# A change to a kernel

A Trainium2 kernel in raw Bass. Each change is traced through the code before it is run; then its result is given, and at the end why.

## The inputs

From the reference program:

~~~python
kernel_name = 'mk_seq_postln_d1_jaxref_r8_310f0e'
~~~

The reference program's inputs, by name, type and shape:

~~~text
L0_attn_x: float32 [16, 512, 128]
L0_attn_Wq: float32 [128, 128]
L0_attn_Wk: float32 [128, 128]
L0_attn_Wv: float32 [128, 128]
L0_attn_Wo: float32 [128, 128]
L0_attn_G1: float32 [128, 8]
L0_attn_G2: float32 [8, 128]
L0_attn_gamma: float32 [128]
L0_attn_beta: float32 [128]
L0_attn_theta: float32 [16, 1, 8]
L0_ffn_router_w: float32 [8, 128]
L0_ffn_rg: float32 [8, 128, 512]
L0_ffn_ru: float32 [8, 128, 512]
L0_ffn_rd: float32 [8, 512, 128]
L0_ffn_sg: float32 [128, 1024]
L0_ffn_su: float32 [128, 1024]
L0_ffn_sd: float32 [1024, 128]
~~~

## The kernel

This version passes the check below. Parts that the changes do not touch are left out, as marked.

~~~python
import concourse.bass as bass
from concourse import mybir
from contextlib import ExitStack
f32 = mybir.dt.float32
f32r = mybir.dt.float32r
bf16 = mybir.dt.bfloat16
i32 = mybir.dt.int32
u32 = mybir.dt.uint32
ALU = mybir.AluOpType
ACT = mybir.ActivationFunctionType
AX = mybir.AxisListType
P = 128
D = 128
B, S = 16, 512
NC = S // P
T = 64
NS = S // T - 1
H, HD = 16, 8
# ... lines 19 to 29 stand in the diff
EPS = 1e-5
EPS_RMS = 2.0 ** -23
# ... lines 32 to 35 left out
def build(nc, x, wqk, wvg, g1t, g2, wo, gamma, beta, theta, rwt, rg, ru, rd, sg, su, sd, out):
    x_v = x.rearrange("b (c p) d -> b p c d", p=P)
    out_v = out.rearrange("b (c p) d -> b p c d", p=P)
    ctx = ExitStack()
    with ctx:
        def sb(name, shape, dt=f32):
            return ctx.enter_context(nc.sbuf_tensor(name, shape, dt))
# ... lines 43 to 51 stand in the diff
        ones = sb("ones", [P, P], bf16)
        headmask = sb("headmask", [P, 2, 64])
# ... lines 54 to 60 left out
        empty = sb("empty", [P, CT * RW])
        zeros = sb("zeros", [P, D])
# ... lines 63 to 79 left out
        QT = sb("QT", [P, 2, 2, 2, 2 * P])
        KT = sb("KT", [P, 2, 2, S])
        QM = sb("QM", [P, 2, 2, 2, 2, 4, P])
        Kt = sb("Kt", [P, 2, NC, 256])
        VP = sb("VP", [P, 2, NC, 512])
# ... lines 85 to 87 left out
        th = sb("th", [P, 2, S])
        y2 = sb("y2", [P, NC, D])
        pos_n = y2[:].rearrange("p c d -> p (c d)")
        wv = sb("wv", [P, NC, D])
        s1 = sb("s1", [P, NC, D])
        before_f, g1t_s, g2_s = wv[:, 0], s1[0:8, 0], s1[0:8, 1]
        x1 = sb("x1", [P, 2, NC, RW])
        x1T = sb("x1T", [P, S])
        st = sb("st", [P, NC, 6])
# ... lines 97 to 111 left out
        slotv = sb("slotv", [P, NC, 8])
        pick = sb("pick", [P, 2 * NC, 8])
# ... lines 114 to 122 stand in the diff
        sf = sb("sf", [P, 2, S])
        xs = empty[:, 0:2 * S].rearrange("p (i c d) -> p i c d", i=2, c=NC)
        def flat(t):
            axes = "abcdef"[:len(t.shape) - 1]
            return t[:].rearrange(f"p {' '.join(axes)} -> p ({' '.join(axes)})")
        xg = flat(QM)[:, 0:2 * CT * RW].rearrange("p (e j d) -> p e j d", e=2, j=CT)
        ye = flat(VP)[:, 0:2 * CT * D].rearrange("p (e j d) -> p e j d", e=2, j=CT)
        wraw = flat(QT).rearrange("p (e g n) -> p e g n", e=2, g=2)
        wd = flat(KT)[:, 0:2 * FR].rearrange("p (e f d) -> p e f d", e=2, f=FR // P)
# ... lines 132 to 153 stand in the diff
        EB = [EB2[:, 0], EB2[:, 1], GB, UB]
        ld_w = sem("weights_loaded"); ld_q = sem("wqk_loaded"); ld_g = sem("wv_g1_g2_loaded"); ld_t = sem("theta_loaded"); z_vp = sem("values_cleared"); z_qm = sem("q_by_head_cleared"); ld_x = sem("x_loaded"); c_pool = sem("pool_constants"); c_id = sem("identity")
        c_dve = sem("dve_constants"); c_sin = sem("table_ready"); c_g = sem("g1g2_product"); c_warm = sem("act_table_warm")
        pe_xT = sem("x_transposed")
        pe_qk = sem("qk_projected")
        pe_vg = sem("vg_projected")
        pe_kt = sem("k_by_token")
        pe_E = sem("energies")
        pe_S = sem("state_summed")
        pe_av0 = sem("first_block_out")
        pe_av = sem("attention_out")
        pe_wo = sem("wo_projected")
        pe_x1T = sem("x1_transposed")
        pe_lg = sem("logits")
        pe_gt = sem("shared_gate")
        pe_up = sem("shared_up")
        pe_dn = sem("shared_down")
        a_x1h = sem("x1hi_ready"); v_x1l = sem("x1lo_ready"); a_sf = sem("shared_silu"); v_h = sem("shared_hidden"); v_xs = sem("shared_added")
        pe_pos = sem("positions")
        a_xhi = sem("xhi_ready"); a_silu = sem("silu_ready"); a_v = sem("v_ready"); a_th = sem("gate_ready")
        a_kt = sem("kt_ready"); a_out = sem("out_copied"); a_x1T = sem("x1T_ready"); a_tw = sem("route_tanh")
# ... lines 175 to 195 stand in the diff
                eng.wait_ge(s, value)
        def last(n):
            return min(n, B - 1)
        def within(b, lo, hi):
            return lo <= b <= hi
# ... lines 201 to 203 left out
        def shared_turn(b):
            if 2 <= b < FIRST_LATE + 2:
# ... lines 206 to 208 left out
        def no_ffn(b):
            return FIRST_LATE + 2 <= b < B
        def position_bank(b):
            if no_ffn(b):
                return GB[:, 0:8 * NC]
            return SBK[:, P:P + 8 * NC]
        def stage2(eng, step):
            for e in range(E):
                step(e, e % 2)
# ... lines 218 to 225 stand in the diff
            sp.dma_start(xin[:, 0], x_v[0]).then_inc(ld_x, 16)
            sp.dma_start(sq[:, 0], wqk).then_inc(ld_q, 16)
            sp.dma_start(theta_s[:], theta).then_inc(ld_t, 16)
            for dst, src in [(g1t_s, g1t), (g2_s, g2), (sq[:, 1, 0:D], wvg)]:
                sp.dma_start(dst, src).then_inc(ld_g, 16)
            for dst, src in [(bet[:], beta.rearrange("(o d) -> o d", o=1).broadcast_to([P, D])), (wo_s[:], wo), (rwt_s[:], rwt),
                             (gam[:], gamma.rearrange("(o d) -> o d", o=1).broadcast_to([P, D]))]:
                sp.dma_start(dst, src).then_inc(ld_w, 16)
            sp.wait_ge(ld_x, 16)
            sp.dma_start(xin[:, 1], x_v[1]).then_inc(ld_x, 16)
            sp.dma_start(sraw[0], sg).then_inc(s_ld, 16)
            sp.dma_start(sraw[1], su).then_inc(s_ld, 16)
# ... lines 238 to 244 stand in the diff
                sp.dma_start(wd[:, par], rd[e].rearrange("(f p) d -> p f d", p=P)).then_inc(e_ld, 16)
# ... lines 246 to 255 stand in the diff
                    need(sp, g_xb, b + 1)
# ... lines 257 to 267 stand in the diff
                    keep_sum(shared_turn(b - 1))
                if within(b, -1, 14):
# ... lines 270 to 273 left out
                    for g2 in (0, 1):
                        for h in range(8):
                            rows = slice(16 * h, 16 * h + 16)
                            sp.dma_start(QM[rows, 1 - par, g2, :, :, h % 4].rearrange("p t c n -> p (t c) n"),
                                         QT[rows, 1 - par, g2].rearrange("p t (c n) -> p (t c) n", c=2)).then_inc(g_qm[g2], 16)
                if b == B:
                    sp.wait_ge(pe_av, 4 * B)
                    load_weights(0, 0)
# ... lines 282 to 292 stand in the diff
            sp.wait_ge(e_ldx, 16)
            load_rows(1, 1)
            def step(e, par):
                if within(e, 0, E - 2):
                    need(sp, e_ld, 48 * (e + 1))
                    need(sp, e_w, 4 * e)
                    need(sp, e_dn, 3 * e)
                    load_weights(e + 1, 1 - par)
                if within(e, 0, E - 3):
                    need(sp, e_ldx, 16 * (e + 2))
                    need(sp, e_xT, 3 * (e + 1))
# ... lines 304 to 359 stand in the diff
            g.memset(ident[:], 0.0).then_inc(c_id, 1)
            gp.wait_ge(c_id, 1)
            g.affine_select(out=ident[:], in_=ident[:], compare_op=ALU.not_equal, fill=1.0, base=0,
                            pattern=[[-1, P]], channel_multiplier=1).then_inc(c_id, 1)
            g.memset(zeros[:], 0.0).then_inc(c_pool, 1)
# ... lines 365 to 367 left out
            gp.wait_ge(c_pool, 3)
            g.affine_select(out=bits[:], in_=bits[:], compare_op=ALU.is_ge, fill=0.0, base=0,
                            pattern=[[-16, 8]], channel_multiplier=1).then_inc(c_pool, 1)
            gp.wait_ge(c_pool, 4)
# ... lines 372 to 383 left out
            for n, rows in ((13, slice(0, T)), (14, slice(T, P))):
                gp.wait_ge(c_pool, n)
                g.affine_select(out=causal[rows], in_=causal[rows], compare_op=ALU.is_ge, fill=0.0, base=0,
                                pattern=[[1, T]], channel_multiplier=-1).then_inc(c_pool, 1)
            gp.wait_ge(c_pool, 15)
# ... lines 389 to 407 left out
            gp.wait_ge(ld_w, 4 * 16)
            def step(b, par):
# ... lines 410 to 417 left out
                if within(b, -1, 14):
                    need(gp, ld_x, 16 * (f + 1))
                    need(gp, v_ln, 8 * (f - 1))
                    g.tensor_tensor(xb[:, 1 - par], xin[:, 1 - par], bet[:].unsqueeze(1).broadcast_to([P, NC, D]),
                                    ALU.add).then_inc(g_xb, 1)
                if b == 1:
                    gp.wait_ge(s_ld, 48)
                    for i in (0, 1):
                        g.tensor_copy(ws_hi[:, i], sraw[i]).then_inc(s_w, 1)
                        gp.wait_ge(s_w, 2 * i + 1)
                        g.tensor_tensor(ws_lo[:, i], sraw[i], ws_hi[:, i].bitcast(f32), ALU.subtract).then_inc(s_w, 1)
                if b in (0, 1):
                    gp.wait_ge(c_pool, 24)
                    gp.wait_ge(g_qm[1], P * (b + 1))
                    for e in range(b * E // 2, (b + 1) * E // 2):
                        gp.dma_start(xg_r[e], empty[:]).then_inc(g_sc, 16)
                if within(b, 2, B + 1):
                    need(gp, g_sc, P * (b - 1))
# ... lines 436 to 441 stand in the diff
                                             oob_is_err=False).then_inc(g_sc, 16)
            stage1(gp, step)
            gp.wait_ge(pe_vg, 2 * B)
            def split(k, kp):
                for i in (0, 1):
                    need(gp, e_ld, 48 * (k + 1))
                    g.tensor_copy(we_hi[:, kp, i], wraw[:, kp, i]).then_inc(e_w, 1)
                    need(gp, e_w, 4 * k + 2 * i + 1)
# ... lines 450 to 490 stand in the diff
        def _(act):
            a = nc.scalar
            act.wait_ge(c_pool, 1)
            a.activation(warm[:], zeros[:, 0:1], ACT.Silu).then_inc(c_warm, 1)
            def clear(t, count):
                return a.activation(t.rearrange("p (a n) -> p a n", n=P), zeros[:].unsqueeze(1).broadcast_to([P, count // P, P]), ACT.Copy)
# ... lines 497 to 503 left out
            def copy_out(b, c, par):
                need(act, pe_av, 4 * b + c + 1)
                need(act, pe_wo, b - 1)
                a.activation(oT[:, par, P * c:P * (c + 1)], OB[:, P * c:P * (c + 1)], ACT.Copy).then_inc(a_out, 1)
            def values(f, par, i):
                need(act, pe_vg, 2 * f + i + 1)
                need(act, pe_av, 4 * (f - 1))
                for c in (0, 1):
                    src = PB[i][:, 256 * c:256 * c + D].rearrange("p (j i d) -> p j i d", j=4, i=4)
                    a.activation(vp_view(par, 2 * i + c), src, ACT.Copy).then_inc(a_v, 1)
                need(act, v_y, f - 1)
                src = PB[i][:].rearrange("p (c n) -> p c n", c=2)[:, :, D:2 * D]
                dst = th[:, par].rearrange("p (c n) -> p c n", c=NC)[:, 2 * i:2 * i + 2]
                a.activation(dst, src, ACT.Tanh, scale=0.5).then_inc(a_th, 1)
            def shared_silu(b, f, q=None):
                q = shared_turn(b) if q is None else q
                if q is not None:
                    need(act, pe_gt, 8 * q + f + 1)
                    need(act, v_h, 8 * q + f - 1)
                    a.activation(sf[:, f % 2], GB[:], ACT.Silu).then_inc(a_sf, 1)
            def step(b, par):
# ... lines 525 to 551 left out
                if b == -1:
                    clear(flat(QM)[:, 32 * P:64 * P], 32 * P).then_inc(z_qm, 1)
# ... lines 554 to 569 left out
                shared_silu(b, 5)
                if front:
                    for i in (0, 1):
                        need(act, pe_kt, 2 * f + i + 1)
                        need(act, pe_S, NS * (f - 1))
                        a.activation(Kt[:, fp, 2 * i:2 * i + 2], PB[i][:].rearrange("p (c n) -> p c n", c=2),
                                     ACT.Copy).then_inc(a_kt, 1)
                if core:
                    copy_out(b, 2, par)
                shared_silu(b, 6)
                if b == B + 1:
                    for f in TILES_B1:
# ... lines 582 to 588 stand in the diff
                        shared_silu(b, f, EARLY - 1)
            def vp_view(par, c):
                v = VP[:, par, c]
                return bass.AP(tensor=v.tensor, offset=v.offset, ap=[list(v.ap[0]), [128, 4], [40, 4], [1, 8]])
            stage1(act, step)
            def split_late(r, n):
                need(act, m_x1T, n)
                a.activation(x1T[:], PB[1][:], ACT.Copy).then_inc(m_a, 1)
                need(act, m_a, n)
                need(act, pe_up, 8 * r)
                a.activation(xhi[:, 1], x1T[:], ACT.Copy).then_inc(a_x1h, 1)
            def step(e, par):
                def split(k, kp, groups):
                    for i in groups:
                        t0, n = GROUPS[i]
                        need(act, e_xT, 3 * k + i + 1)
                        if i == 0:
                            need(act, e_gu, 12 * (k - 1))
                        a.activation(xgT_hi[:, kp, P * t0:P * (t0 + n)], PB[(3 * kp + i) % 2][:, 0:P * n],
                                     ACT.Copy).then_inc(e_hi, 1)
                def group(n):
                    for f in range(4):
                        k = 12 * e + 4 * n + f
                        need(act, e_gt, k + 1)
# ... lines 613 to 625 stand in the diff
                group(0)
                if within(e, 0, E - 2):
                    split(e + 1, 1 - par, (0, 1))
# ... lines 629 to 679 stand in the diff
            v = nc.vector
            n_c = [0]
            dve.sem_inc(v_pos, 2)
# ... lines 683 to 688 left out
            link(v.tensor_reduce(cosine[:], bits[:], AX.X, ALU.add))
            link(v.tensor_scalar(phase[:, 0:1], cosine[:], 0.25, None, ALU.mult))
# ... lines 691 to 695 left out
            v.tensor_tensor(xlo[:, 0], PB[0][:], xhi[:, 0].bitcast(f32), ALU.subtract).then_inc(v_xlo, 1)
# ... lines 697 to 713 left out
            def turn(f, fp, i):
                dst = QT[:, fp, :, i] if i < 2 else KT[:, fp, i % 2]
# ... lines 716 to 725 left out
            def mask(b, par, c, i):
                if within(b, 0, B - 1):
# ... lines 728 to 732 left out
                    if k < NS:
                        need(dve, pe_S, NS * b + k + 1)
                        need(dve, pe_av, 4 * (b - 1) + (k + 1) // 2 + 1)
                        v.tensor_tensor(SM[:, k], SBK[:, 0:128], headmask[:].rearrange("p t n -> p (t n)"),
                                        ALU.mult).then_inc(v_S, 1)
            def shared_add(par, q):
                if q is not None:
                    need(dve, pe_dn, q + 1)
                    need(dve, xs_free, q + 1)
                    v.tensor_tensor(xs[:, 1 - par], x1[:, 1 - par, :, 0:D],
                                    UB[:].rearrange("p (c d) -> p c d", c=NC), ALU.add).then_inc(v_xs, 1)
            def shared_hidden(b, f, q=None):
                q = shared_turn(b) if q is None else q
                if q is not None:
# ... lines 747 to 751 left out
                    v.tensor_tensor(hs[:, f], sf[:, f % 2], UB[:], ALU.mult).then_inc(v_h, 1)
            def moments(src, dst, n, s_bn, s_ag):
                for c in range(NC):
                    v.bn_stats(st[:, c], src[:, c]).then_inc(s_bn, 1)
                need(dve, s_bn, 4 * n + 4)
                for c in range(NC):
                    v.bn_aggr(dst[:, c], st[:, c]).then_inc(s_ag, 1)
                need(dve, s_ag, 4 * n + 4)
# ... lines 760 to 766 stand in the diff
                v.tensor_scalar(x1[:, buf, :, D], x1[:, buf, :, D], 2.0 * S, None, ALU.add).then_inc(v_tok, 1)
            def step(b, par):
                f, fp = b + 1, 1 - par
                front = within(b, -1, 14)
                back, route = within(b, 1, B), within(b, 2, B + 1)
                R = 9 * (b - 2)
                mask(b, par, 0, 0)
                if within(b, 0, 14):
                    need(dve, a_xhi, f + 1)
                    need(dve, pe_vg, 2 * f)
                    v.tensor_tensor(xlo[:, 0], PB[0][:], xhi[:, 0].bitcast(f32), ALU.subtract).then_inc(v_xlo, 1)
# ... lines 778 to 781 left out
                if q is not None:
                    need(dve, a_x1h, q + 1)
                    v.tensor_tensor(xlo[:, 1], x1T[:], xhi[:, 1].bitcast(f32), ALU.subtract).then_inc(v_x1l, 1)
# ... lines 785 to 827 left out
                if back:
# ... lines 829 to 834 left out
                    for c in range(NC):
                        v.scalar_tensor_tensor(s1[:, c], wv[:, c], rs[:, c:c + 1], xb[:, 1 - par, c], ALU.mult,
                                               ALU.add).then_inc(v_ln, 1)
# ... lines 838 to 844 left out
                if back:
                    need(dve, v_ln, 8 * b)
                    moments(s1, mv2, 2 * (b - 1) + 1, v_bn, v_ag)
                    v.tensor_scalar(vq[:, 0], mv2[:, :, 1], EPS, None, ALU.add).then_inc(v_M2, 1)
# ... lines 849 to 853 left out
                    v.tensor_tensor(vq[:, 1], vq[:, 1], mv2[:, :, 1], ALU.mult).then_inc(v_M2, 1)
                    need(dve, v_M2, 3 * (b - 1) + 3)
                    v.tensor_scalar(vq[:, 1], vq[:, 1], EPS_RMS, None, ALU.add).then_inc(v_ve, 1)
                if route:
                    need(dve, pe_pos, b - 1)
                    posb = position_bank(b).rearrange("p (c e) -> p c e", c=NC)
                    v.tensor_scalar(over[:], posb, float(CAP), FAR, ALU.is_ge, ALU.mult).then_inc(v_P, 1)
                    v.tensor_tensor(slotv[:], posb, eoff[:], ALU.add).then_inc(v_pos, 1)
                if not no_ffn(b):
                    mask(b, par, 3, 1)
# ... lines 864 to 886 stand in the diff
                    scale_x1(b, 1 - par)
                shared_hidden(b, 7)
                if b >= B:
                    for f in (TILES_B[1:], TILES_END)[b - B]:
                        shared_hidden(b, f, EARLY - 1)
                    if b == B + 1:
                        shared_add(par, EARLY - 1)
            stage1(dve, step)
# ... lines 895 to 908 stand in the diff
                        t0, n = GROUPS[i]
                        need(dve, e_hi, 3 * k + i + 1)
                        if i == 0:
                            need(dve, e_gu, 12 * (k - 1))
                        cols = slice(P * t0, P * (t0 + n))
                        v.tensor_tensor(xgT_lo[:, kp, cols], PB[(3 * kp + i) % 2][:, 0:P * n],
                                        xgT_hi[:, kp, cols].bitcast(f32), ALU.subtract).then_inc(e_lo, 1)
                def group(n):
                    hp = (n + par) % 2
                    for f in range(4):
                        k = 12 * e + 4 * n + f
                        w = P * GROUPS[n][1]
                        need(dve, e_silu, k + 1)
                        need(dve, e_gu, k + 1)
                        if f == 0:
# ... lines 924 to 929 stand in the diff
                if within(e, 0, E - 2):
                    split(e + 1, 1 - par, (0, 1))
# ... lines 932 to 962 stand in the diff
                    n = 8 * r + f
                    need(dve, a_sf, n + 1)
                    need(dve, pe_up, n + 1)
                    if f == 0:
                        need(dve, pe_dn, r)
                    v.tensor_tensor(hs[:, f], sf[:, f % 2], (UB[:], EB2[:, 1])[f % 2], ALU.mult).then_inc(v_h, 1)
                def split(n, r):
                    need(dve, a_x1h, r + 1)
# ... lines 971 to 1022 stand in the diff
            t = nc.tensor
            pe.wait_ge(c_id, 2)
            def three(dst, w_hi, w_lo, x_hi, x_lo):
                t.matmul(dst, w_hi, x_hi, start=True, stop=False)
                t.matmul(dst, w_hi, x_lo, start=False, stop=False)
                return t.matmul(dst, w_lo, x_hi, start=False, stop=True)
# ... lines 1029 to 1045 left out
            def step(b, par):
# ... lines 1047 to 1049 left out
                def energies(c):
# ... lines 1051 to 1055 left out
                    for t2 in (0, 1):
                        for s in (0, 1):
                            tok = slice(T * s, T * (s + 1))
                            for r in (0, 1):
                                rows = slice(64 * r, 64 * r + 64)
# ... lines 1061 to 1257 left out
            def step(e, par):
                def turn_rows(k, kp, groups):
                    need(pe, e_ldx, 16 * (k + 1))
                    for i in groups:
                        t0, n = GROUPS[i]
# ... lines 1263 to 1330 left out
def kernel(**inputs):
# ... lines 1332 to 1348 left out
    args = [nc.dram_tensor(k, v.shape, _mybir.dt.from_np(v.dtype), kind="ExternalInput").ap() for k, v in arrays.items()]
    args.append(nc.dram_tensor("out_x", (B, S, D), _mybir.dt.float32, kind="ExternalOutput").ap())
# ... lines 1351 to 1353 left out
~~~

## The check

Each version is built for the chip and then run in the instruction-level simulator with its race detector on. The run must end, and the outputs must be finite and agree with the reference within bounds. A version can fail by a data race, a semaphore race, a deadlock, NaN or inf, wrong values, a read of memory that it has not written, or a refusal by the build. The simulator fills memory that was never written with NaN and refuses most reads of bytes that still belong to an earlier tile. The race detector takes semaphore waits and drains, with what follows from them, as order. Queue order serves between TensorE's matmuls and transposes, except in the row-tile case below; on another engine it does not order a compute instruction's write after an earlier compute instruction's read, whatever the distance. It also counts as data races, when nothing orders them, two engines on one PSUM bank and 32-partition quadrant, reads included; two matmuls from different row tiles of one tiling mode into one bank and quadrant; and two Pool instructions in which different Q7 cores both read or both write the same 16 partitions, the cores being counted from each operand's start partition. A wait on an engine's compute instruction covers its earlier compute instructions. Most reads of SBUF or PSUM bytes last written under another tensor's name are refused, padding included.

## Change 1, to the kernel above

~~~diff
--- before.py
+++ after.py
@@ -19,11 +19,12 @@
 E, FR, FS = 8, 512, 1024
 CAP = int(1.25 * B * S / E)
 SLOTS = E * CAP
-RW = D + 2
+RW = D + 3
 NT = B * S
 NOWHERE = 4.0 * NT
 CT = CAP // P
 LATE = 5
+NB = 6
 FIRST_LATE = B - 1 - LATE
 EARLY = B - LATE
 GROUPS = [(0, 4), (4, 4), (8, 2)]
@@ -43,9 +44,9 @@
         def sem(name):
             return ctx.enter_context(nc.semaphore(name))
         xg_d = nc.dram_tensor("dispatched_rows", [SLOTS, RW], f32, kind="Internal").ap()
-        yd_d = nc.dram_tensor("expert_rows", [2 * NT, D], f32, kind="Internal").ap()
-        x1_d = nc.dram_tensor("x1_rows", [B, P, NC * D], f32, kind="Internal").ap()
-        weight_d = nc.dram_tensor("weights", [B, P, 2 * NC], f32, kind="Internal").ap()
+        sum_d = nc.dram_tensor("summed_rows", [NT, D], f32, kind="Internal").ap()
+        sum_b = sum_d.rearrange("(b p c) d -> b p (c d)", b=B, p=P)
+        x1_d = nc.dram_tensor("x1_rows", [LATE, P, NC * D], f32, kind="Internal").ap()
         ident = sb("ident", [P, P])
         causal = sb("causal", [P, T])
         before = sb("before", [P, P], bf16)
@@ -114,9 +115,7 @@
         slotf = sb("slotf", [P, 2 * NC])
         gap = sb("gap", [P, NC])
         gapr = sb("gapr", [P, NC])
-        tw = sb("tw", [P, NC])
         slot = sb("slot", [P, 2, 2 * NC], i32)
-        wts = sb("wts", [P, 2, 2 * NC])
         ws_hi = sb("ws_hi", [P, 2, FS], f32r)
         ws_lo = sb("ws_lo", [P, 2, FS], f32r)
         sd_s = sb("sd_s", [P, FS // P, D])
@@ -132,22 +131,16 @@
         he = sb("he", [P, 2, FR // P, S])
         sraw = [flat(he)[:, 0:FS], flat(he)[:, FS:2 * FS]]
         hs = flat(he).rearrange("p (f n) -> p f n", n=S)
-        ge = flat(QM)[:, 0:24 * P].rearrange("p (m k c d) -> p m k c d", m=3, k=2, c=NC)
-        xc = flat(QM)[:, 24 * P:36 * P].rearrange("p (m c d) -> p m c d", m=3, c=NC)
-        xo = flat(QM)[:, 36 * P:48 * P].rearrange("p (m c d) -> p m c d", m=3, c=NC)
-        x1t = flat(QM)[:, 48 * P:52 * P].rearrange("p (c d) -> p c d", c=NC)
-        y3 = [y2] + [flat(QM)[:, P * i:P * (i + 4)].rearrange("p (c d) -> p c d", c=NC) for i in (56, 60)]
-        x1a = flat(QM)[:, 52 * P:56 * P].rearrange("p (c d) -> p c d", c=NC)
+        ac = flat(QM)[:, 0:NB * NC * P].rearrange("p (i c d) -> p i c d", i=NB, c=NC)
+        x1t = flat(QM)[:, 60 * P:64 * P].rearrange("p (c d) -> p c d", c=NC)
         expert = sb("expert", [P, 1])
         second = sb("second", [P, CT])
-        goal = sb("goal", [P, CT])
+        share = sb("share", [P, 2, CT])
         goal_i = sb("goal_i", [P, 2, CT], i32)
-        w3 = [wv[:], s1[:], th[:, 0].rearrange("p (c d) -> p c d", c=NC)]
-        mv3 = sb("mv3", [P, 3, NC, 2])
-        minus_mean = sb("minus_mean", [P, 3, NC])
-        rs3 = sb("rs3", [P, 3, NC])
-        shift = sb("shift", [P, 3, NC])
-        wts3 = sb("wts3", [P, 3, 2 * NC])
+        mv3 = sb("mv3", [P, NB, NC, 2])
+        minus_mean = sb("minus_mean", [P, NB, NC])
+        rs3 = sb("rs3", [P, NB, NC])
+        shift = sb("shift", [P, NB, NC])
         EB2 = ctx.enter_context(nc.psum_tensor("energy_banks", [P, 2, 512], f32))
         banks = [ctx.enter_context(nc.psum_tensor(f"bank{i}", [P, 512], f32)) for i in range(6)]
         PB, OB, SBK, GB, UB = banks[0:2], banks[2], banks[3], banks[4], banks[5]
@@ -175,21 +168,21 @@
         v_xlo = sem("xlo_ready"); v_qk = sem("qk_turned"); v_mask = sem("energies_masked"); v_S = sem("state_masked")
         v_y = sem("gated"); v_bn = sem("stats"); v_ag = sem("moments"); v_ve = sem("variance_eps"); v_ln = sem("ln_steps")
         v_x1 = sem("x1_ready"); v_lg = sem("logits_copied"); v_rt = sem("route_steps"); v_M = sem("choices_ready")
-        v_gap = sem("gap_ready"); v_slot = sem("slots_ready"); v_pos = sem("positions_read"); v_wts = sem("weights_ready")
+        v_gap = sem("gap_ready"); v_slot = sem("slots_ready"); v_pos = sem("positions_read")
         v_e0 = sem("first_expert_noted"); v_tok = sem("tokens_noted")
         v_M2 = sem("mean_square_steps"); v_P = sem("slot_steps")
         g_xb = sem("x_beta"); g_r1 = sem("rstd1"); g_r2 = sem("rstd2")
         g_sc = sem("rows_dispatched")
         g_qm = (sem("q_by_head_first"), sem("q_by_head_second"))
-        sp_x1 = sem("sums_stored"); sp_rt = sem("route_stored"); xs_free = sem("sums_kept"); rt_free = sem("route_kept")
+        sp_x1 = sem("sums_stored"); xs_free = sem("sums_kept")
         e_ld = sem("expert_weights_loaded"); e_ldx = sem("expert_rows_loaded"); e_xT = sem("e_transposed"); e_gt = sem("e_gate"); e_gu = sem("e_up"); e_dn = sem("e_down")
         e_hi = sem("e_xhi"); e_lo = sem("e_xlo"); e_silu = sem("e_silu"); e_h = sem("e_hidden"); e_y = sem("e_copied")
         e_w = sem("e_weights_split"); s_ld = sem("shared_loaded"); s_w = sem("shared_split")
-        y_fill = sem("expert_rows_cleared"); e_ix = sem("e_goal_steps"); e_goal = sem("e_goals")
+        e_ix = sem("e_goal_steps"); e_goal = sem("e_goals")
         e_sc = (sem("e_scattered_even"), sem("e_scattered_odd"))
-        m_ld = [sem(f"m_loaded{i}") for i in range(3)]; m_st = [sem(f"m_stored{i}") for i in range(3)]
-        m_x1 = sem("m_x1_loaded"); m_x1a = sem("m_x1_to_add_loaded"); m_x1T = sem("m_x1_transposed"); m_a = sem("m_x1T_ready")
-        m_z = sem("m_sums"); m_s = sem("m_shift"); m_w1 = sem("m_weighted"); m_w = sem("m_first_sums"); sp_x1b = sem("x1_stored")
+        m_ld = [sem(f"m_loaded{i}") for i in range(NB)]; m_st = [sem(f"m_stored{i}") for i in range(NB)]
+        m_x1 = sem("m_x1_loaded"); m_x1T = sem("m_x1_transposed"); m_a = sem("m_x1T_ready")
+        m_s = sem("m_shift"); sp_x1b = sem("x1_stored")
         m_bn = sem("m_stats"); m_ag = sem("m_moments"); m_ve = sem("m_variance_eps"); m_r = sem("m_rstd"); m_o = sem("m_normed")
         def need(eng, s, value):
             if value > 0:
@@ -218,8 +211,15 @@
         def stage3(eng, group):
             for g in range(6):
                 group(g)
-        def sums_of(g):
-            return {0: (0, 1), 5: (-1, 0)}.get(g, (-1, 0, 1))
+        def late(i):
+            return B - 1 if i == LATE - 1 else FIRST_LATE + i
+        EARLY_SUMS = [m for m in range(B) if m not in [late(i) for i in range(LATE)]]
+        JOBS = [[(m, False) for m in EARLY_SUMS[0:2]]]
+        for g in range(1, LATE):
+            JOBS.append([(late(g - 1), True)] + [(m, False) for m in EARLY_SUMS[3 * g - 1:3 * g + 2]])
+        JOBS.append([(late(LATE - 1), True)])
+        FIRST_JOB = [sum(len(x) for x in JOBS[:g]) for g in range(LATE + 1)]
+        ALL_JOBS = [j for x in JOBS for j in x]
         block = ctx.enter_context(nc.Block())
         @block.sync
         def _(sp):
@@ -238,7 +238,6 @@
             sp.dma_start(sd_s[:], sd.rearrange("(f p) d -> p f d", p=P)).then_inc(s_ld, 16)
             sp.wait_ge(c_pool, 1)
             sp.sem_inc(xs_free, 2)
-            sp.sem_inc(rt_free, 2)
             def load_weights(e, par):
                 sp.dma_start(wraw[:, par, 0], rg[e]).then_inc(e_ld, 16)
                 sp.dma_start(wraw[:, par, 1], ru[e]).then_inc(e_ld, 16)
@@ -246,10 +245,7 @@
             def load_rows(e, par):
                 sp.dma_start(xg[:, par], xg_r[e]).then_inc(e_ldx, 16)
             xg_r = xg_d.rearrange("(e p j) d -> e p j d", e=E, p=P)
-            fill_r = yd_d.rearrange("(b p j) d -> b p j d", b=B, p=P)
             def step(b, par):
-                if within(b, 0, B - 1):
-                    sp.dma_start(fill_r[b], zeros[:].unsqueeze(1).broadcast_to([P, 2 * NT // (B * P), D])).then_inc(y_fill, 16)
                 if within(b, 0, 13):
                     need(sp, ld_x, 16 * (b + 2))
                     need(sp, pe_xT, b + 1)
@@ -257,11 +253,13 @@
                     sp.dma_start(xin[:, par], x_v[b + 2]).then_inc(ld_x, 16)
                 if (FIRST_LATE + 2 <= b < B or b == B + 1):
                     need(sp, v_x1, 4 * (b - 1))
-                    sp.dma_start(x1_d[b - 2].rearrange("p (c d) -> p c d", c=NC), x1[:, par, :, 0:D]).then_inc(sp_x1b, 16)
-                    need(sp, sp_x1b, 16 * min(b - 2 - FIRST_LATE + 1, LATE))
+                    n = min(b - 2 - FIRST_LATE + 1, LATE)
+                    for dst in (sum_b[b - 2], x1_d[n - 1]):
+                        sp.dma_start(dst.rearrange("p (c d) -> p c d", c=NC), x1[:, par, :, 0:D]).then_inc(sp_x1b, 16)
+                    need(sp, sp_x1b, 32 * n)
                 def keep_sum(q):
                     need(sp, v_xs, q + 1)
-                    sp.dma_start(x1_d[b - 3], xs[:, 1 - par].rearrange("p c d -> p (c d)")).then_inc(sp_x1, 16)
+                    sp.dma_start(sum_b[b - 3], xs[:, 1 - par].rearrange("p c d -> p (c d)")).then_inc(sp_x1, 16)
                     need(sp, sp_x1, 16 * (q + 1))
                     sp.sem_inc(xs_free, 1)
                 if shared_turn(b - 1) is not None:
@@ -282,11 +280,6 @@
                 if b == B + 1:
                     sp.wait_ge(g_sc, P * (B + 1))
                     load_rows(0, 0)
-                if within(b, 2, B + 1):
-                    need(sp, v_wts, b - 1)
-                    sp.dma_start(weight_d[b - 2], wts[:, par]).then_inc(sp_rt, 16)
-                    need(sp, sp_rt, 16 * (b - 1))
-                    sp.sem_inc(rt_free, 1)
                 if b == B + 1:
                     keep_sum(EARLY - 1)
             stage1(sp, step)
@@ -304,56 +297,32 @@
                     need(sp, e_goal, e + 1)
                     load_rows(e + 2, par)
             stage2(sp, step)
-            ge_r = yd_d.rearrange("(m p c) d -> m p (c d)", p=P, c=NC)
-            def load_batch(m, i):
-                if m != B - 1:
-                    sp.dma_start(xc[:, i].rearrange("p c d -> p (c d)"), x1_d[m]).then_inc(m_ld[i], 16)
-                for k in (0, 1):
-                    sp.dma_start(ge[:, i, k].rearrange("p c d -> p (c d)"), ge_r[m + k * B]).then_inc(m_ld[i], 16)
-                sp.dma_start(wts3[:, i], weight_d[m]).then_inc(m_ld[i], 16)
-            def load_x1(dst, r, s):
-                sp.dma_start(dst.rearrange("p c d -> p (c d)"), x1_d[r]).then_inc(s, 16)
+            def load_x1(n):
+                need(sp, m_x1T, n - 1)
+                sp.dma_start(x1t.rearrange("p c d -> p (c d)"), x1_d[n - 1]).then_inc(m_x1, 16)
+            def load_sums(n):
+                if n < B:
+                    need(sp, m_st[n % NB], 16 * (n // NB))
+                    sp.dma_start(ac[:, n % NB].rearrange("p c d -> p (c d)"), sum_b[ALL_JOBS[n][0]]).then_inc(m_ld[n % NB], 16)
             sp.wait_ge(e_goal, E)
             sp.wait_ge(e_xT, 3 * E)
-            load_x1(x1t, FIRST_LATE, m_x1)
-            load_x1(x1a, FIRST_LATE, m_x1a)
-            sp.wait_ge(m_x1T, 1)
-            load_x1(x1t, FIRST_LATE + 1, m_x1)
+            load_x1(1)
+            load_x1(2)
             sp.wait_ge(e_sc[0], 16 * CT * E // 2)
             sp.wait_ge(e_sc[1], 16 * CT * E // 2)
-            for i in range(3):
-                sp.sem_inc(m_st[i], 16)
-            load_batch(B - 2, 0)
-            load_batch(0, 1)
+            for n in range(NB):
+                load_sums(n)
             def group(g):
-                q = EARLY + g
-                def late(i):
-                    return B - 1 if i == LATE - 1 else FIRST_LATE + i
                 if within(g, 1, LATE - 2):
-                    need(sp, m_x1T, g + 1)
-                    load_x1(x1t, late(g + 1), m_x1)
-                for j in range(3 if within(g, 0, 4) else 2):
-                    n = 3 * g + j
-                    def load_next():
-                        if within(n, 0, B - 3):
-                            need(sp, m_z, 4 * n)
-                            load_batch(n + 1 if n < B - 3 else B - 1, (j + 2) % 3)
-                    if g < 4 or j > 0:
-                        load_next()
-                    if j == 0 and within(g, 1, 4):
-                        need(sp, v_xs, q)
-                        sp.dma_start(x1_d[late(g - 1)], xs[:, 0].rearrange("p c d -> p (c d)")).then_inc(sp_x1, 16)
-                        load_x1(x1a, late(g), m_x1a)
-                        need(sp, sp_x1, 16 * q)
-                    if g == 4 and j == 0:
-                        load_next()
-                    if within(n, 1, B):
-                        need(sp, m_o, 4 * n + 4)
-                        m = n - 2 if 1 < n < B else {1: B - 2, B: B - 1}[n]
-                        sp.dma_start(out_v[m], xo[:, (j + 2) % 3]).then_inc(m_st[(j + 2) % 3], 16)
+                    load_x1(g + 2)
+                for k, (m, is_late) in enumerate(JOBS[g]):
+                    n = FIRST_JOB[g] + k
+                    need(sp, m_o, 4 * (n + 1))
+                    sp.dma_start(out_v[m], ac[:, n % NB]).then_inc(m_st[n % NB], 16)
+                    load_sums(n + NB)
             stage3(sp, group)
-            for i, n in enumerate((6, 5, 5)):
-                sp.wait_ge(m_st[i], 16 * (n + 1))
+            for i in range(NB):
+                sp.wait_ge(m_st[i], 16 * len(range(i, B, NB)))
         @block.gpsimd
         def _(gp):
             g = nc.gpsimd
@@ -436,6 +405,7 @@
                     need(gp, v_slot, b - 1)
                     need(gp, v_e0, b - 1)
                     need(gp, v_tok, b - 1)
+                    need(gp, a_tw, b - 1)
                     for j in range(2 * NC):
                         g.indirect_dma_start(out=xg_d, out_offset=bass.IndirectOffsetOnAxis(ap=slot[:, par, j:j + 1], axis=0),
                                              in_=x1[:, par, j % NC, :], in_offset=None, bounds_check=SLOTS - 1,
@@ -450,41 +420,27 @@
                     g.tensor_tensor(we_lo[:, kp, i], wraw[:, kp, i], we_hi[:, kp, i].bitcast(f32),
                                     ALU.subtract).then_inc(e_w, 1)
             split(0, 0)
-            gp.wait_ge(y_fill, 16 * B)
+            gp.wait_ge(sp_x1, 16 * EARLY)
+            gp.wait_ge(sp_x1b, 32 * LATE)
             def step(e, par):
                 if within(e, 0, E - 2):
                     split(e + 1, 1 - par)
                 need(gp, e_goal, e + 1)
+                need(gp, e_sc[1 - par], 8 * CT * (e + par))
                 for n, (t0, cnt) in enumerate(GROUPS):
                     need(gp, e_y, 3 * e + n + 1)
                     for t in range(t0, t0 + cnt):
-                        g.indirect_dma_start(out=yd_d, out_offset=bass.IndirectOffsetOnAxis(ap=goal_i[:, par, t:t + 1], axis=0),
-                                             in_=ye[:, par, t, :], in_offset=None, bounds_check=2 * NT - 1,
-                                             oob_is_err=False).then_inc(e_sc[par], 16)
+                        g.indirect_dma_start(out=sum_d, out_offset=bass.IndirectOffsetOnAxis(ap=goal_i[:, par, t:t + 1], axis=0),
+                                             in_=ye[:, par, t, :], in_offset=None, bounds_check=NT - 1,
+                                             oob_is_err=False, compute_op=ALU.add).then_inc(e_sc[par], 16)
             stage2(gp, step)
             def group(g):
-                def first_sum(j):
-                    m, i = 3 * g + j, j % 3
-                    final = m == B - 1
-                    need(gp, m_ld[i], 64 * (g + (0 if j < 0 else 1 if j < 3 else 2)) - (16 if final else 0))
-                    need(gp, m_z, 4 * (m - 1))
-                    x_in = xs[:, 0] if final else xc[:, i]
-                    nc.gpsimd.tensor_tensor(w3[i], ge[:, i, 0], wts3[:, i, 0:NC].unsqueeze(2).broadcast_to([P, NC, D]),
-                                            ALU.mult).then_inc(m_w1, 1)
-                    need(gp, m_w1, m + 1)
-                    if final:
-                        need(gp, v_xs, B)
-                    nc.gpsimd.tensor_tensor(w3[i], w3[i], x_in, ALU.add).then_inc(m_w, 1)
-                if g == 0:
-                    first_sum(0)
-                for j in sums_of(g):
-                    m, i = 3 * g + j, j % 3
-                    if within(m, 0, B - 2):
-                        first_sum(j + 1)
-                    need(gp, m_ve, 2 * (m + 1))
-                    need(gp, m_o, 4 * (m - 1))
+                for n in range(FIRST_JOB[g], FIRST_JOB[g] + len(JOBS[g])):
+                    i = n % NB
+                    need(gp, m_ve, 2 * (n + 1))
+                    need(gp, m_o, 4 * (n - NB + 1))
                     nc.gpsimd.tensor_tensor(rs3[:, i], ve[:], minus_half[:, 0:NC], ALU.pow).then_inc(m_r, 1)
-                    need(gp, m_r, m + 1)
+                    need(gp, m_r, n + 1)
                     nc.gpsimd.tensor_tensor(shift[:, i], minus_mean[:, i], rs3[:, i], ALU.mult).then_inc(m_s, 1)
             stage3(gp, group)
         @block.scalar
@@ -582,7 +538,7 @@
                         shared_silu(b, f, EARLY - 1)
                 if within(b, 2, B + 1):
                     need(act, v_gap, b - 1)
-                    a.activation(tw[:], gapr[:], ACT.Tanh, scale=0.5).then_inc(a_tw, 1)
+                    a.activation(x1[:, par, :, D + 2], gapr[:], ACT.Tanh, scale=0.5).then_inc(a_tw, 1)
                 shared_silu(b, 7)
                 if b >= B:
                     for f in (TILES_B, TILES_END)[b - B]:
@@ -613,13 +569,6 @@
                         need(act, e_h, k - 1)
                         w = P * GROUPS[n][1]
                         a.activation(sq[:, f % 2, 0:w], EB[f % 2][:, 0:w], ACT.Silu).then_inc(e_silu, 1)
-                def rows(n):
-                    t0, cnt = GROUPS[n]
-                    need(act, e_dn, 3 * e + n + 1)
-                    if n == 0:
-                        need(act, e_sc[par], 8 * CT * (e - par))
-                    a.activation(ye[:, par, t0:t0 + cnt], (OB, SBK)[(n + par) % 2][:, 0:P * cnt].rearrange("p (t d) -> p t d", t=cnt),
-                                 ACT.Copy).then_inc(e_y, 1)
                 last_one = e == E - 1
                 if e == 0:
                     split(0, 0, (0, 1, 2))
@@ -629,51 +578,38 @@
                 group(1)
                 if within(e, 0, E - 2):
                     split(e + 1, 1 - par, (2,))
-                if last_one:
-                    rows(0)
                 group(2)
                 if last_one:
                     need(act, e_gu, 12 * E)
                     split_late(EARLY, 1)
-                else:
-                    rows(0)
-                rows(1)
-                rows(2)
             stage2(act, step)
-            act.sem_inc(m_o, 4)
             def group(g):
                 r = EARLY + g
-                def normed(j, cs=range(NC)):
-                    m = 3 * g + j
-                    need(act, m_s, m + 1)
-                    need(act, m_st[j % 3], 16 * (g + (j == 0)))
+                def normed(n, cs=range(NC)):
+                    i = n % NB
+                    need(act, m_s, n + 1)
                     for c in cs:
-                        a.activation(xo[:, j % 3, c], y3[j % 3][:, c], ACT.Identity, scale=rs3[:, j % 3, c:c + 1],
-                                     bias=shift[:, j % 3, c:c + 1]).then_inc(m_o, 1)
+                        a.activation(ac[:, i, c], ac[:, i, c], ACT.Identity, scale=rs3[:, i, c:c + 1],
+                                     bias=shift[:, i, c:c + 1]).then_inc(m_o, 1)
                 def shared_silu(f):
                     need(act, pe_gt, 8 * r + f + 1)
                     need(act, v_h, 8 * r + f - 1)
                     a.activation(sf[:, f % 2], (GB[:], EB2[:, 0])[f % 2], ACT.Silu).then_inc(a_sf, 1)
-                if g == 5:
-                    normed(-2)
-                    normed(-1)
-                    normed(0)
-                    return
-                if g == 0:
-                    for f in range(8):
-                        shared_silu(f)
-                    split_late(r + 1, 2)
-                    normed(0)
+                n = FIRST_JOB[g]
+                if g == LATE:
+                    normed(n)
                     return
                 for f in range(8):
                     shared_silu(f)
-                    if f in (1, 2):
-                        normed(-2, ((0, 1), (2, 3))[f - 1])
-                    if f in (4, 5):
-                        normed(-1, ((0, 1), (2, 3))[f - 4])
-                if within(g, 0, 3):
+                    if g > 0:
+                        normed(n - 1 + f // 4, (f % 4,))
+                if within(g, 0, LATE - 2):
                     split_late(r + 1, g + 2)
-                normed(0)
+                if g == 0:
+                    normed(n)
+                elif g < LATE - 1:
+                    normed(n + 1)
+                    normed(n + 2)
             stage3(act, group)
         @block.vector
         def _(dve):
@@ -760,7 +696,7 @@
             def scale_x1(b, buf):
                 need(dve, g_r2, b)
                 need(dve, g_sc, P * (b - 1))
-                need(dve, sp_x1b, 16 * min(b - 2 - FIRST_LATE, LATE - 1))
+                need(dve, sp_x1b, 32 * min(b - 2 - FIRST_LATE, LATE - 1))
                 for c in range(NC):
                     v.tensor_scalar(x1[:, buf, c, 0:D], s1[:, c], mv2[:, c, 0:1], rr[:, buf, 0, c:c + 1],
                                     ALU.subtract, ALU.mult).then_inc(v_x1, 1)
@@ -864,23 +800,19 @@
                 shared_hidden(b, 6)
                 if route:
                     v.tensor_reduce(seen_f[:], mb[:].rearrange("p c e -> p e c"), AX.X, ALU.add).then_inc(v_P, 1)
-                    need(dve, v_P, 5 * (b - 2) + 2)
+                    need(dve, v_P, 4 * (b - 2) + 2)
                     need(dve, v_pos, b + 1)
                     v.tensor_tensor(slotv[:], slotv[:], over[:], ALU.add).then_inc(v_P, 1)
                     v.tensor_tensor(seen[:], seen[:], seen_f[:], ALU.add).then_inc(v_M, 1)
-                    need(dve, v_P, 5 * (b - 2) + 3)
+                    need(dve, v_P, 4 * (b - 2) + 3)
                     v.tensor_copy(x1[:, par, :, D + 1], ixf[:, 0]).then_inc(v_e0, 1)
                     for k in (0, 1):
                         v.tensor_tensor(pick[:, NC * k:NC * (k + 1)], oh[:, NC * k:NC * (k + 1)], slotv[:],
                                         ALU.mult).then_inc(v_M, 1)
                     need(dve, v_M, 6 * (b - 2) + 6)
                     v.tensor_reduce(slotf[:], pick[:], AX.X, ALU.add).then_inc(v_P, 1)
-                    need(dve, v_P, 5 * (b - 2) + 4)
-                    need(dve, rt_free, b - 1)
+                    need(dve, v_P, 4 * (b - 2) + 4)
                     v.tensor_scalar(slot[:, par], slotf[:], float(SLOTS), None, ALU.min).then_inc(v_slot, 1)
-                    need(dve, a_tw, b - 1)
-                    v.tensor_scalar(wts[:, par, 0:NC], tw[:], 0.5, 0.5, ALU.mult, ALU.add).then_inc(v_P, 1)
-                    v.tensor_scalar(wts[:, par, NC:2 * NC], tw[:], -0.5, 0.5, ALU.mult, ALU.add).then_inc(v_wts, 1)
                 if b == B:
                     shared_hidden(b, TILES_B[0], EARLY - 1)
                 if back and not no_ffn(b):
@@ -895,14 +827,17 @@
             def step(e, par):
                 def goals(k, kp):
                     need(dve, e_ldx, 16 * (k + 1))
-                    v.tensor_scalar(second[:], xg[:, kp, :, D + 1], expert[:, 0:1], float(NT), ALU.not_equal,
+                    v.tensor_scalar(second[:], xg[:, kp, :, D + 1], expert[:, 0:1], 2.0, ALU.is_equal,
                                     ALU.mult).then_inc(e_ix, 1)
-                    need(dve, e_ix, 3 * k + 1)
-                    v.tensor_tensor(goal[:], second[:], xg[:, kp, :, D], ALU.add).then_inc(e_ix, 1)
+                    need(dve, e_ix, 4 * k + 1)
+                    v.scalar_tensor_tensor(second[:], second[:], 1.0, xg[:, kp, :, D + 2], ALU.subtract,
+                                           ALU.mult).then_inc(e_ix, 1)
                     v.tensor_scalar(expert[:], expert[:], 1.0, None, ALU.add).then_inc(e_ix, 1)
-                    need(dve, e_ix, 3 * k + 3)
+                    need(dve, e_ix, 4 * k + 3)
+                    v.tensor_scalar(share[:, kp], second[:], 0.5, 0.5, ALU.mult, ALU.add).then_inc(e_ix, 1)
+                    need(dve, e_ix, 4 * k + 4)
                     need(dve, e_sc[kp], 8 * CT * (k - kp))
-                    v.tensor_scalar(goal_i[:, kp], goal[:], NOWHERE, None, ALU.min).then_inc(e_goal, 1)
+                    v.tensor_scalar(goal_i[:, kp], xg[:, kp, :, D], NOWHERE, None, ALU.min).then_inc(e_goal, 1)
                 goals(e, par)
                 def split(k, kp, groups):
                     for i in groups:
@@ -924,6 +859,13 @@
                             need(dve, e_dn, 3 * e + n - 1)
                         v.tensor_tensor(he[:, hp, f, 0:w], sq[:, f % 2, 0:w], EB[2 + f % 2][:, 0:w],
                                         ALU.mult).then_inc(e_h, 1)
+                def rows(n):
+                    t0, cnt = GROUPS[n]
+                    need(dve, e_dn, 3 * e + n + 1)
+                    if n == 0:
+                        need(dve, e_sc[par], 8 * CT * (e - par))
+                    v.tensor_tensor(ye[:, par, t0:t0 + cnt], (OB, SBK)[(n + par) % 2][:, 0:P * cnt].rearrange("p (t d) -> p t d", t=cnt),
+                                    share[:, par, t0:t0 + cnt].unsqueeze(2).broadcast_to([P, cnt, D]), ALU.mult).then_inc(e_y, 1)
                 if e == 0:
                     split(0, 0, (0, 1, 2))
                 group(0)
@@ -932,31 +874,26 @@
                 group(1)
                 if within(e, 0, E - 2):
                     split(e + 1, 1 - par, (2,))
+                rows(0)
                 group(2)
+                rows(1)
+                rows(2)
             stage2(dve, step)
             def group(g):
                 r = EARLY + g
-                def weighted(j):
-                    m, i = 3 * g + j, j % 3
-                    need(dve, m_w, m + 1)
-                    need(dve, m_o, 4 * (m - 1))
+                def stats(n):
+                    need(dve, m_ld[n % NB], 16 * (n // NB + 1))
+                    need(dve, m_ag, 4 * n)
                     for c in range(NC):
-                        v.scalar_tensor_tensor(y3[i][:, c], ge[:, i, 1, c], wts3[:, i, NC + c:NC + c + 1], w3[i][:, c],
-                                               ALU.mult, ALU.add).then_inc(m_z, 1)
-                def stats(j):
-                    m = 3 * g + j
-                    need(dve, m_z, 4 * m + 4)
-                    need(dve, m_ag, 4 * m)
-                    for c in range(NC):
-                        v.bn_stats(st[:, c], y3[j % 3][:, c]).then_inc(m_bn, 1)
-                def spread(j):
-                    m = 3 * g + j
-                    i = j % 3
-                    need(dve, m_bn, 4 * m + 4)
+                        v.bn_stats(st[:, c], ac[:, n % NB, c]).then_inc(m_bn, 1)
+                def spread(n):
+                    i = n % NB
+                    need(dve, m_bn, 4 * n + 4)
+                    need(dve, m_s, n - NB + 1)
                     for c in range(NC):
                         v.bn_aggr(mv3[:, i, c], st[:, c]).then_inc(m_ag, 1)
-                    need(dve, m_ag, 4 * m + 4)
-                    need(dve, m_r, m)
+                    need(dve, m_ag, 4 * n + 4)
+                    need(dve, m_r, n)
                     v.tensor_scalar(minus_mean[:, i], mv3[:, i, :, 0], -1.0, None, ALU.mult).then_inc(m_ve, 1)
                     v.tensor_scalar(ve[:], mv3[:, i, :, 1], EPS, None, ALU.add).then_inc(m_ve, 1)
                 def hidden(f):
@@ -971,52 +908,26 @@
                     v.tensor_tensor(xlo[:, 1], x1T[:], xhi[:, 1].bitcast(f32), ALU.subtract).then_inc(v_x1l, 1)
                 def added(r, n):
                     need(dve, pe_dn, r + 1)
-                    need(dve, m_x1a, 16 * n)
-                    need(dve, sp_x1, 16 * r)
-                    v.tensor_tensor(xs[:, 0], x1a, UB[:].rearrange("p (c d) -> p c d", c=NC), ALU.add).then_inc(v_xs, 1)
+                    need(dve, m_ld[n % NB], 16 * (n // NB + 1))
+                    v.tensor_tensor(ac[:, n % NB], ac[:, n % NB], UB[:].rearrange("p (c d) -> p c d", c=NC), ALU.add).then_inc(v_xs, 1)
+                    need(dve, v_xs, r + 1)
+                n = FIRST_JOB[g]
                 if g == 0:
                     split(0, r)
-                    for f in range(8):
+                else:
+                    added(r - 1, n)
+                for f in range(8):
+                    if g < LATE:
                         hidden(f)
-                    weighted(0)
-                    split(1, r + 1)
-                    stats(0)
-                    spread(0)
-                    added(r, 1)
-                    weighted(1)
-                    stats(1)
-                    spread(1)
-                    return
-                if g == 5:
-                    weighted(-1)
-                    stats(-1)
-                    spread(-1)
-                    added(r - 1, g)
-                    weighted(0)
-                    stats(0)
-                    spread(0)
-                    return
-                hidden(0)
-                weighted(-1)
-                hidden(1)
-                stats(-1)
-                hidden(2)
-                spread(-1)
-                hidden(3)
-                weighted(0)
-                hidden(4)
-                stats(0)
-                hidden(5)
-                spread(0)
-                hidden(6)
-                hidden(7)
-                weighted(1)
-                if within(g, 0, 3):
+                    if g > 0 and f == 0:
+                        stats(n)
+                    if g > 0 and f == 1:
+                        spread(n)
+                if within(g, 0, LATE - 2):
                     split(g + 1, r + 1)
-                stats(1)
-                spread(1)
-                if within(g, 0, 3):
-                    added(r, g + 1)
+                for k in range(n + (g > 0), n + len(JOBS[g])):
+                    stats(k)
+                    spread(k)
             stage3(dve, group)
         @block.tensor
         def _(pe):
~~~

### Trace

1. Hunks in order.
- RW 130→131, NB=6.
- `yd_d` and `weight_d` give way to `sum_d` [8192,128]; `x1_d` shrinks to 5 batches.
- `tw`, `wts`, `goal`, `wts3` go; `share` comes; `ac` covers QM columns 0:3072, `x1t` 7680:8192.
- Semaphores `v_wts`, `rt_free`, `y_fill`, `m_z`, `m_w` and others go. JOBS tables come.
- SP stores late x1 twice and initialises the sums in `sum_b`; its tail is rewritten.
- Pool waits on `a_tw` and scatters with `compute_op=ALU.add`.
- Act writes tanh into x1 column D+2 and loses `rows`.
- DVE: `v_P` goes from 5 to 4 per step, `goals` gains `share`, `rows` moves in, the tail is rewritten.

2. Job tables. FIRST_LATE=10, EARLY=11. `late(0..4)` = 10,11,12,13,15. EARLY_SUMS = 0..9,14. JOBS = [0,1], [10,2,3,4], [11,5,6,7], [12,8,9,14], [13], [15]: 16 jobs, FIRST_JOB = 0,2,6,10,14,15. Every batch appears once.

3. Is every row of `sum_d` initialised before an accumulate reads it? `keep_sum` runs at b=3..12 for batches 0..9, and at b=17 for 14: 11 times 16. Late stores run at b=12..15 (batches 10..13, n=1..4) and b=17 (15, n=min(6,5)=5): 5 times 32. Pool holds `gp.wait_ge(sp_x1, 16 * EARLY)` and `gp.wait_ge(sp_x1b, 32 * LATE)`. That is 176 and 160, both exact totals. `scale_x1` at b waits for 32·min(b-12,4), which covers the store of batch b-3 from the buffer it overwrites.

4. Can two accumulates meet on one row? The Trainium skill's DMA page says an accumulate reads its destination and writes it later, and that indices must be unique inside one DMA. A token has two choices in different experts, so rows repeat only across experts. `need(gp, e_sc[1 - par], 8 * CT * (e + par))`, CT=10: e=1 gives e_sc[0]≥160, e=2 gives e_sc[1]≥160, e=7 gives e_sc[0]≥640. Each is the full count through the preceding expert. Within one expert, tokens are distinct; empty slots carry an out-of-range goal as before, capped at 32768 against bound 8191 (the fill line is left out). Accumulation is issued from Pool, which is the legal engine.

5. Dispatch column. Tanh writes `x1[:, par, :, D + 2]` after `v_gap`. Could scatter b-4 still read that buffer? The `scale_x1` call for b-1 waited for g_sc≥128(b-2), which includes that scatter, and `v_gap` of step b comes later on DVE. Pool waits for `a_tw` ≥ b-1 before scattering, so the column is written.

6. Removed waits. DVE no longer waits for `a_tw`; can it rewrite `gapr` while the previous tanh reads? The write lies in left-out lines. For steps through 14 `need(dve, a_xhi, f + 1)` appears to wait on an Act instruction of the current step, behind the old tanh. Later steps depend on logits made from an Act copy of x1T; that copy's placement is unprinted, so this stays a small uncertainty. `slot[:, par]` lost `rt_free`, but that guarded the weight store; the scatter that read slot is covered by the g_sc wait of the `scale_x1` call for b-1. `v_P` increments are over, seen_f, slotv, slotf: four, matching 4(b-2)+2,+3,+4.

7. Shares. First choice: 2, minus 1, times tw = tw, share 0.5+0.5tw. Second: 0.5-0.5tw. These equal the old weights. `e_ix`: compare, subtract-multiply, expert increment, share: four, waits 4k+1, 4k+3, 4k+4. Does writing `share[:, kp]` overtake `rows` of k-2? Waiting for 4k+1, an increment of a later DVE instruction, covers those rows. `load_rows(e+2)` waits for `e_goal`, after all xg reads.

8. `rows` on DVE: one PSUM input, one SBUF broadcast, SBUF output: legal. Could it deadlock? Group(2) already waited at f=0 for e_dn≥3e+1, which is what rows(0) needs. rows(2) needs 3e+3 before group(0) of e+1; previously Act's rows(2) blocked the same SiLU steps that DVE group(0) consumes. The e_sc[par] target refers to expert e-2, already required by `goals`. No new cycle. The overwritten VP region was last read by PE, before e_dn.

9. Tail buffers. `ac` overlaps xg; SP first waits for `e_goal` 8, `e_xT` 24 and both e_sc at 640. `load_sums(n+6)` waits for m_st count n//6+1, after out n. For n=6: m_st[0]≥16; last, n=15: m_st[3]≥32. Final waits are 3,3,3,3,2,2 stores. In each slot one load and one store is in flight, so no counter is met by foreign increments.

10. Tail arithmetic. stats(n) waits for m_ld[n%6]≥16(n//6+1) and m_ag≥4n. spread(n) waits for m_s≥n-5, freeing minus_mean of n-6, and m_r≥n, freeing `ve`. Pool waits for m_o≥4(n-5) before replacing rs3 and shift. Act's in-place Identity waits for m_s≥n+1, behind stats through m_ve. `added` waits on its own v_xs before stats reads `ac`. All closed.

11. Tail progress. Act order: g0: 0; g1: 1,2,3,4; g2: 5..8; g3: 9..12; g4: 13,14; g5: 15. DVE: 0,1; 2..5; 6..9; 10..13; 14; 15. SP loads x1 number 3 after m_o≥8, meaning normed(1) in Act g1 through f=3. Would PE need that x1 sooner? Formerly the same load followed normed of m=1 at f=2, and Act takes the transpose only after all eight SiLUs; PE's lines are left out. Sum n=9 needs store 3 (Act g1); n=13 needs store 7 (end of Act g2, before DVE g3 ends); n=15 needs store 9. None waits on its own consumer.

12. Weighing. SBUF growth is a few hundred bytes. The riskiest access is the accumulating scatter, closed by the e_sc[1-par] wait and the two store waits. Unprinted PE order and gapr placement remain as residual doubt. The forecast is a pass.

Verdict before the run: it passes the check (chance of passing: 80 in 100).

### Result

The version passed the check. It also gave the right result on a Trainium2 chip.

## Why change 1 passed

A near version deadlocked:

~~~text
DeadlockException: Deadlock detected!
simulate(): machine quiescent with 40 timeline(s) still parked — deadlock:
  Core 0: DVE waits for an instruction of its own.
  Core 0: DVE is stuck at I-3873 (EventSemaphore, just before kernel.py:805): slot_steps (Sem160) is 6 and must be >= 7. DVE I-3874 (TensorTensor, kernel.py:805) would add 1, but comes 1 instruction after this wait, on the same engine; 57 more instructions
~~~

From that version to this one:

~~~diff
--- before.py
+++ after.py
@@ -801,9 +801,9 @@
                 if route:
                     v.tensor_reduce(seen_f[:], mb[:].rearrange("p c e -> p e c"), AX.X, ALU.add).then_inc(v_P, 1)
-                    need(dve, v_P, 5 * (b - 2) + 2)
+                    need(dve, v_P, 4 * (b - 2) + 2)
                     need(dve, v_pos, b + 1)
                     v.tensor_tensor(slotv[:], slotv[:], over[:], ALU.add).then_inc(v_P, 1)
                     v.tensor_tensor(seen[:], seen[:], seen_f[:], ALU.add).then_inc(v_M, 1)
-                    need(dve, v_P, 5 * (b - 2) + 3)
+                    need(dve, v_P, 4 * (b - 2) + 3)
                     v.tensor_copy(x1[:, par, :, D + 1], ixf[:, 0]).then_inc(v_e0, 1)
                     for k in (0, 1):
@@ -812,5 +812,5 @@
                     need(dve, v_M, 6 * (b - 2) + 6)
                     v.tensor_reduce(slotf[:], pick[:], AX.X, ALU.add).then_inc(v_P, 1)
-                    need(dve, v_P, 5 * (b - 2) + 4)
+                    need(dve, v_P, 4 * (b - 2) + 4)
                     v.tensor_scalar(slot[:, par], slotf[:], float(SLOTS), None, ALU.min).then_inc(v_slot, 1)
                 if b == B:
~~~

DVE waits on its own counter `v_P`, so each target must match the increments issued before it. The change removes the `wts` line that carried the fifth `v_P` increment. Four remain per routed step: `over`, `seen_f`, `slotv`, `slotf`. The version that passed therefore waits for `4 * (b - 2) + 2`, `+ 3` and `+ 4`.

The near version kept the factor 5. At b=2 the factor multiplies zero and nothing shows. At b=3 the count is 4 from the previous step plus `over` and `seen_f`, which is 6, while `5 * (b - 2) + 2` asks for 7. The message reports exactly this: `slot_steps` "is 6 and must be >= 7", and the instruction that would add 1 comes after the wait on the same engine. With the factor 4 the target at b=3 is 6, already met. The rule comes from the code's counts and from the message: an engine cannot pass a wait whose missing increment stands behind it in its own stream.

The accumulating scatter into `sum_d` is the other risky place. The skill's DMA page says that a write landing between an accumulate's read and its write is lost. `need(gp, e_sc[1 - par], 8 * CT * (e + par))` orders consecutive experts, and the `sp_x1` and `sp_x1b` waits (176 and 160) order initialisation first. No run of a version without these waits is shown here.

The trace in hindsight. The forecast was right. Step 6 decided the near version's point: it counted four `v_P` increments and matched them to the new targets. Step 4 closed the accumulate hazard; its targets 160, 160 and 640 recount correctly.

Step 7 is false in "waits for `e_goal`, after all xg reads": `e_goal` is a DVE increment, and at e=0, where `goals` comes before `split`, it covers only DVE's reads. The reads for the transposes are covered by the separate `need(sp, e_xT, 3 * (e + 1))`.

Step 6's `gapr` doubt and step 11's PE order rested on left-out lines; the simulator pass shows no fault there in that run, and the chip run gave the right result.

To carry over. When a removed instruction carried a semaphore increment, recount the increments per step and check every multiplier of that counter at the second trip too, because where it multiplies zero at the first trip, as here, that hides the error.
